# A change to a kernel

A Trainium2 kernel in raw Bass. Each change is traced through the code before it is run; then its result is given, and at the end why.

## The inputs

From the reference program:

~~~python
kernel_name = 'mk_adaln_ffn_d2_seqx_r4_87d449'
~~~

The reference program's inputs, by name, type and shape:

~~~text
x: float32 [64, 64, 1024]
cond_128: float32 [64, 128]
fside_S_0: float32 [64]
L0_cond_weight: float32 [64, 16, 9]
L0_cond_c_weight: float32 [64, 128]
L0_ffn_weight: float32 [1024, 1024]
L1_cond_W0: float32 [128, 128]
L1_cond_b0: float32 [128]
L1_cond_W1: float32 [128, 128]
L1_cond_b1: float32 [128]
L1_cond_W2: float32 [128, 8]
L1_cond_b2: float32 [8]
L1_cond_weight: float32 [8, 64, 64, 1]
L1_cond_bias_k: float32 [8, 64]
L1_ffn_W: float32 [1024, 1024]
L1_ffn_b: float32 [1024]
L1_ffn_A: float32 [1024, 32]
L1_ffn_Bmat: float32 [32, 1024]
L1_ffn_LiMEs: float32 [8, 32]
~~~

## The kernel

This version passes the check below. Parts that the changes do not touch are left out, as marked.

~~~python
from contextlib import ExitStack
import numpy as np
import concourse.bass as bass
from concourse import mybir
F32 = mybir.dt.float32
F16 = mybir.dt.float16
BF16 = mybir.dt.bfloat16
U32 = mybir.dt.uint32
I32 = mybir.dt.int32
ALU = mybir.AluOpType
ACT = mybir.ActivationFunctionType
AX = mybir.AxisListType
P = 128
B, CH, L = 64, 64, 1024
GRP, CG = 4, 16
TAPS = 9
PH = 8
MB = L // PH
MW = MB + 1
NT = B // 2
NL = L // P
HALF = L // 2
NK, HID = 8, 128
R, E = 32, 8
ZR = R + E
# ... lines 26 to 28 left out
ZW = 64 + ZR
QMAX = 127.0
HALF_BIAS = 1536.0
MAGIC = 12582912.0 + 0x6600
# ... lines 33 to 40 left out
PACK = {}
PACK_W = 0
for _name, _n in (("condT", B), ("w_ctx", GRP * P), ("fside", GRP), ("mw0", HID), ("mw1", HID), ("mw2", NK), ("mb01", 2), ("mb2", NK),
                  ("w8", NL * E), ("a", NL * R), ("limes", R), ("mixb", CH), ("limes4", 4 * R)):
    PACK[_name] = slice(PACK_W, PACK_W + _n)
    PACK_W += _n
PACK_1 = PACK["w8"].start
def program(nc, x, x_phases, conv_taps, pack, w_nat, w_rows, w_q, mix_w, w_b, b_ffn, out):
    ctx = ExitStack()
    with ctx:
        ctx.enter_context(nc.allow_non_contiguous_dma(reason="small weights"))
        def sb(name, shape, dt):
            return ctx.enter_context(nc.sbuf_tensor(name, shape, dt))
        sems = {}
        def sem(name):
            if name not in sems:
                sems[name] = ctx.enter_context(nc.semaphore(name))
            return sems[name]
        def wait(eng, name, val):
            if val > 0:
                eng.wait_ge(sem(name), val)
        ffn_wT = sb("ffn_wT", [P, 2, NL, L], F16)
        wq_nat = ffn_wT[:, :, :, :].rearrange("p a c l -> p (a c l)").bitcast(F32)
# ... lines 64 to 70 stand in the diff
        mixT = sb("mixT", [P, NT, P], F32)
        mix_flat = mixT[:, :, :].rearrange("p a t -> p (a t)").bitcast(F16)
        zT = sb("zT", [P, NTOK], F32)
        agg = zT[:, 0:CH * 32].rearrange("b (i o) -> b i o", i=CH)
        x_in = sb("x_in", [P, 3, L], F32)
        x_ph = sb("x_ph", [P, 3, GRP * 2 * MW], F32)
        yb = sb("yb", [P, 2, 8, MB], F32)
        yv = sb("yv", [P, 8, MB], F32)
        yq_both = sb("yq_both", [P, 2, L], BF16)
        yq = yv[:, :, :].bitcast(F16).rearrange("p s (m w) -> p s m w", w=2)[:, :, :, 0]
        yqT = yq_both[:, :, :].rearrange("p a (s m) -> p a s m", s=PH)
        f_both = sb("f_both", [P, 2, L], F16)
        f16 = f_both[:, 0, :]
        abs_junk = f_both[:, 1, :].bitcast(BF16)
        x1 = sb("x1", [P, 2, L], F32)
        wst = sb("wst", [P, 2, L], F32)
        wsc_b = sb("wsc_b", [P, L], F32)
        bias_b = sb("bias_b", [P, L], F32)
        wsum_b = sb("wsum_b", [P, L], F32)
        row_bias = sb("row_bias", [P, L], F32)
        b_rank = row_bias[0:R, :]
        ident = sb("ident", [P, P], F32)
        identb = sb("identb", [P, P], BF16)
# ... lines 94 to 96 left out
        conv_w = sb("conv_w", [P, GRP, 16 * CG], F32)
        pk = sb("pk", [P, PACK_W], F32)
# ... lines 99 to 101 left out
        ybias = sb("ybias", [P, B, GRP], F32)
        agg_b = sb("agg_b", [B, CH], F32)
# ... lines 104 to 106 left out
        b_ends = sb("b_ends", [P, 2, NL], F16)
        h0 = sb("h0", [HID, B], F32)
        h1 = sb("h1", [HID, B], F32)
# ... lines 110 to 119 stand in the diff
        z_w = sb("z_w", [P, NL, ZW], F16)
        z_col = sb("z_col", [P, 1], F32)
        scal = sb("scal", [P, 1], F32)
# ... lines 123 to 136 left out
        chanmax_rep = sb("chanmax_rep", [8, PH, CG], F32)
        yscale = sb("yscale", [P, 8], F32)
        yinv = sb("yinv", [P, 8], F32)
# ... lines 140 to 149 left out
        b_parts = sb("b_parts", [3 * R + 5, L], F16)
# ... lines 151 to 164 left out
        gate = yb[:, 0, :, :].rearrange("p n (j e) -> p n j e", e=E)
        top8 = yv[:, 0, :].rearrange("p (j e) -> p j e", e=E)
        gateT = wsc_b[:, 0:P]
        ps = ctx.enter_context(nc.psum_tensor("ps", [P, 8 * 512], F32))
        def bank(n, k=1):
            return ps[:, n * 512:(n + k) * 512]
        ps_conv, ps_mix, ps_tr, ps_small, ps_dense = bank(0, 2), bank(2, 2), bank(4), bank(5), bank(6, 2)
        ps_trh = ps_tr.bitcast(F16)
        ps_g = bank(2, 4)
        agg_dram = nc.dram_tensor("agg_scratch", [2, B, CH, 32], F32, kind="Internal").ap()
        ends_dram = nc.dram_tensor("ends_scratch", [3, NT, P], F16, kind="Internal").ap()
        rows_dram = nc.dram_tensor("rows_scratch", [4, L], F16, kind="Internal").ap()
        aggb_dram = nc.dram_tensor("aggb_scratch", [B * CH], F32, kind="Internal").ap()
        x1_dram = nc.dram_tensor("x1_scratch", [NT, P, L], F32, kind="Internal").ap()
        x2_dram = nc.dram_tensor("x2_scratch", [KEPT, P, L], F32, kind="Internal").ap()
        def acc_bank(t, h):
# ... lines 181 to 186 stand in the diff
            return bank(6 + h) if n % 2 == 0 else bank(h)
        def delta_bank(n, h):
            return bank(2 + 2 * (n % 2) + h)
        def pair_banks(j):
            return bank(6 + j % 2), bank(0), bank(7 - j % 2)
        def x2_slot(n):
            return (KEPT + n) % RING
        def xb(n):
            s = n % NXB
            if s == 0:
                return x_ph[:, 2, 0:L]
            if s < 4:
                return x_in[:, s - 1, :]
            return x1[:, s - 4, :] if s < 6 else wst[:, s - 6, :]
        stage_b = (row_bias[:, :], conv_w[:, :, :].rearrange("p g n -> p (g n)"))
        def t_stage(q, r):
            return wst[:, r, :] if q % 2 == 0 else stage_b[r]
        t_homes = (x_ph[:, :, :].rearrange("p s n -> p (s n)")[:, 0:2 * L].bitcast(F16), wqT_flat[:, NTOK:2 * NTOK],
                   mix_flat[:, 0:4 * L], mix_flat[:, 4 * L:8 * L])
# ... lines 206 to 217 left out
        def _(sp):
            def load_wq(o):
                sp.dma_start(wq_nat[:, o * L:(o + 1) * L], w_q[o * P:(o + 1) * P, :]).then_inc(sem(f"wq_loaded{o}"), 16)
            def load_phases(t):
                wait(sp, "conv_ready", t - 2)
                sp.dma_start(x_ph[:, t % 3, :], x_phases[t]).then_inc(sem(f"ph_loaded{t % 3}"), 16)
# ... lines 224 to 226 left out
            load_wq(0)
            sp.dma_start(pk[:, 0:PACK_1], pack[:, 0:PACK_1]).then_inc(sem("pack1_loaded"), 16)
            load_wq(1)
# ... lines 230 to 240 stand in the diff
            sp.dma_start(bias_flat[:, :], b_ffn.rearrange("(p n) -> p n", n=NL)).then_inc(sem("flat_loaded"), 16)
            load_wq(6)
            load_wq(7)
            load_x(0)
            load_phases(2)
            load_x(1)
            sp.dma_start(b_rank, w_b).then_inc(sem("b_loaded"), 16)
            load_phases(3)
            load_x(2)
            sp.wait_ge(sem("agg_ready"), 4)
            for h in range(2):
                sp.dma_start(agg_dram[h], agg[h * B:(h + 1) * B]).then_inc(sem("scratch_saved"), 16)
            sp.wait_ge(sem("scratch_saved"), 32)
            sp.wait_ge(sem("mixT_zeroed"), 2)
            for h in range(2):
                for e in range(2):
                    sp.dma_start(mixT[e * CH:(e + 1) * CH, :, e * CH + 32 * h:e * CH + 32 * h + 32],
                                 agg_dram[h].rearrange("(t e) i o -> e i t o", e=2)[e]).then_inc(sem("mixT_loaded"), 16)
            sp.wait_ge(sem("agg_b_ready"), 1)
            sp.dma_start(aggb_dram.rearrange("(b o) -> b o", o=CH), agg_b[:, :]).then_inc(sem("scratch_saved"), 16)
            sp.wait_ge(sem("scratch_saved"), 48)
            sp.dma_start(zT[64:ZW, :], aggb_dram.rearrange("(a n) -> a n", a=1).to_broadcast([ZR, NTOK])).then_inc(sem("agg_b_loaded"), 16)
            sp.dma_start(mixb_row[:, :], aggb_dram.rearrange("(t p) -> t p", p=P)).then_inc(sem("agg_b_loaded"), 16)
            def save_x1(t):
                wait(sp, "x1_ready", 2 * t + 2)
                sp.dma_start(x1_dram[t], x1[:, t % 2, :]).then_inc(sem(f"x1_saved{t % 2}"), 16)
# ... lines 267 to 317 left out
            for c in range(1, NT + 3):
# ... lines 319 to 332 left out
                if c == 2:
                    sp.dma_start(bias_b[:, :], b_ffn.rearrange("(a l) -> a l", a=1).to_broadcast([P, L])).then_inc(sem("bias_loaded"), 16)
# ... lines 335 to 369 left out
        def _(pe):
            mm, tr = nc.tensor.matmul, nc.tensor.transpose
            def wq_transposed(o):
                pe.wait_ge(sem("wq_rounded"), o + 1)
# ... lines 374 to 379 stand in the diff
                last.then_inc(sem("wqT_psum"), 1)
            def wq_scales_out(h):
                pe.wait_ge(sem("wq_rounded"), 4 * h + 4)
# ... lines 383 to 401 stand in the diff
                xp = x_ph[:, t % 3, :].rearrange("p (g b m) -> p g b m", g=GRP, b=2)
                lo, hi = slice(0, P // 2), slice(P // 2, P)
                here, there = slice(0, MB), slice(1, MW)
                def part(g, o, k, w, view, first=False, last=False):
                    return mm(ps_conv[o, g * 2 * MB:(g + 1) * 2 * MB], conv_w[k, g, w.start + o.start:w.start + o.stop], xp[k, g, :, view],
                              start=first, stop=last, skip_group_check=True)
                for g in range(GRP):
                    if g == 2 and t > 3:
                        wait(pe, "f_ready", 2 * t - 4)
                    part(g, lo, slice(0, P), slice(P, 2 * P), here, first=g % 2 == 0)
                    part(g, hi, slice(0, P), slice(0, P), there, first=g % 2 == 0)
                for g in range(2):
                    part(g, lo, hi, slice(0, P), there, last=g == 1)
                    part(g + 2, lo, lo, slice(0, P), there, last=g == 1)
                    part(g, hi, lo, slice(P, 2 * P), here, last=g == 1)
                    last = part(g + 2, hi, hi, slice(P, 2 * P), here, last=g == 1)
                last.then_inc(sem("conv_ready"), 1)
            def z_done(c):
                return max(2 * (c // 2) - 4, 0)
            def row_total(t):
                wait(pe, "x1sum_ready", t + 1)
                wait(pe, "yinv_ready", min(t + 3, NT))
                wait(pe, "bound_ready", 2 * t - 1 if t > NT - 3 else 0)
                top = x1sum[:, t % 2:t % 2 + 1].bitcast(BF16)[:, 1:2]
                mm(ps_small[:, 140:141], ones_b[:, :], top, start=True, stop=True).then_inc(sem("total_psum"), 1)
            def tokens_out(t):
                wait(pe, "yv_ready", t + 1)
                wait(pe, "yqT_ready", t)
                if t == 0:
                    pe.wait_ge(sem("agg_ready"), 4)
                for s in range(8):
                    last = tr(ps_trh[:, s * P:(s + 1) * P], yq[:, s, :], identh[:, :])
                last.then_inc(sem("yqT_psum"), 1)
            def mix(t):
                if t == 0:
                    pe.wait_ge(sem("mixT_loaded"), 64)
                wait(pe, "x1_ready", 2 * t + 2)
                wait(pe, "lo_ready", 2 * t)
                for k in range(NL):
                    for j in range(2):
                        for e in range(2):
                            b, l = slice(e * CH, (e + 1) * CH), k * P + j * 64
                            last = mm(bank(2 + e)[j * 64:(j + 1) * 64, k * CH:(k + 1) * CH], x1[b, t % 2, l:l + 64], mixT[b, t, b],
                                      start=True, stop=True)
                last.then_inc(sem("mix_ready"), 2)
            def int_product(t, h, lo=0, hi=PH):
                if lo == 0:
                    wait(pe, "yqT_ready", t + 1)
                    wait(pe, "f_ready", 2 * t - 1 + h)
                    if t == 0:
                        pe.wait_ge(sem("wqT_ready"), 4 * h + 4)
                        pe.wait_ge(sem("wsc_ready"), h + 1)
                    elif h == 1:
                        wait(pe, "yb_ready", min(t + 3, NT))
                    if t >= NT - 2:
                        pe.wait_ge(sem("yb_ready"), NT)
                for p in range(lo, hi):
                    last = mm(acc_bank(t, h), yqT[:, t % 2, p, :], wqT[:, p, h * HALF:(h + 1) * HALF], start=p == 0, stop=p == PH - 1)
                if hi == PH:
                    last.then_inc(sem("acc_ready"), 1)
            def max_rows(t):
                wait(pe, "rowmax_ready", t + 1)
                wait(pe, "bound_ready", 2 * (t - 3) + 1)
                tr(ps_small[0:8, 0:P], rowmax[:, :], ident[:, :]).then_inc(sem("rowmaxT_ready"), 1)
            def max_back(t):
                wait(pe, "chanmax_ready", t + 1)
                tr(ps_small[:, 128:136], chanmax_rep[:, :, :].rearrange("p a c -> p (a c)"), ident[0:8, 0:8]).then_inc(sem("max_psum"), 1)
            def z_bias_sums():
                pe.wait_ge(sem("z_w_ready"), 1)
                for n, c in ((0, 0), (1, 64)):
                    for k in range(NL):
                        last = mm(bank(7)[64:ZW, 0:1], z_w[:, k, c:c + ZR], ones16[:, 0:1],
                                  start=n == 0 and k == 0, stop=n == 1 and k == NL - 1)
                last.then_inc(sem("z_col_psum"), 1)
            def rank_pair(t):
# ... lines 477 to 480 left out
                if t >= NT - 4:
                    pe.wait_ge(sem("yqT_ready"), NT)
                s = t % RING
                rank = rank_bank(t)
                for k in range(NL):
                    mm(rank[0:ZW, 0:2 * P], z_w[:, k, :], x2_cols[:, s:s + 2, 0, k, :], start=k == 0, stop=False, skip_group_check=True)
                for k in range(NL):
                    o = 64 * (k % 2)
                    last = mm(rank[o:o + ZR, 0:2 * P], z_w[:, k, 0:ZR], x2_cols[:, s:s + 2, 1, k, :],
                              start=False, stop=k >= NL - 2, skip_group_check=True)
                last.then_inc(sem("z_psum"), 1)
            anchors = zT.rearrange("p (j a e) -> p j a e", a=P, e=2)
            def logits_out(j):
                wait(pe, "z_ready", 2 * j + 2)
                if j == 0:
                    pe.wait_ge(sem("gate_w_ready"), 1)
                    pe.wait_ge(sem("limesT_ready"), 1)
                o = 256 + j * 2 * E
                return mm(ps_small[:, o:o + 2 * E], anchors[0:ZR, j, :, 1], gate_w[:, :], start=True, stop=True)
            def dense(n, h, lo=0, hi=NL):
                if lo == 0:
# ... lines 502 to 512 left out
                for k in range(lo, hi):
                    for i, (a, w) in enumerate(((0, 0), (0, 1), (1, 0))):
                        last = mm(o, x2_cols[:, x2_slot(n), a, k, :], ffn_wT[:, w, k, h * HALF:(h + 1) * HALF],
                                  start=k == 0 and i == 0, stop=k == NL - 1 and i == 2)
                if hi == NL:
                    last.then_inc(sem("dense_ready"), 1)
            def warm(n):
                for _ in range(n):
                    mm(bank(3)[:, 0:P], identb[:, :], identb[:, :], start=True, stop=True)
            pe.wait_ge(sem("ident_ready"), 2)
            warm(24)
            pe.wait_ge(sem("pack1_loaded"), 16)
            for g in range(GRP):
                last = mm(ps_small[:, 128 + g * B:128 + (g + 1) * B], pk[:, PACK["w_ctx"]][:, g * P:(g + 1) * P],
# ... lines 527 to 563 stand in the diff
            pe.wait_ge(sem("yinv_ready"), 2)
            tr(ps_small[0:7, 160:288], s_max[:, :], ident[:, :]).then_inc(sem("s_top_psum"), 1)
            conv(2)
            pe.wait_ge(sem("s_top_ready"), 1)
            mm(ps_small[:, 300:307], s_top[:, 0:1].to_broadcast([7, P]), ident[0:7, 0:7], start=True, stop=True).then_inc(sem("s_top_psum"), 1)
            int_product(0, 1)
            tokens_out(1)
            pe.wait_ge(sem("s_scale_ready"), 1)
            max_rows(2)
            max_back(2)
# ... lines 574 to 579 left out
            for c in range(3, NT):
                conv(c)
                mix(c - 3)
                if c == W_BOUND + 1:
                    wait(pe, "yinv_ready", c)
                    pe.wait_ge(sem("w_top_ready"), 1)
                    mm(ps_small[:, 300:301], w_top[:, 0:1].to_broadcast([1, P]), ident[0:1, 0:1], start=True, stop=True).then_inc(sem("w_top_psum"), 1)
# ... lines 587 to 590 left out
                int_product(c - 2, 0, 0, 4)
                row_total(c - 3)
                int_product(c - 2, 0, 4, 8)
                int_product(c - 2, 1, 0, 3)
# ... lines 595 to 602 left out
                if c == W_BOUND:
                    pe.wait_ge(sem("w_max_ready"), 1)
                    wait(pe, "yinv_ready", c + 1)
                    tr(ps_small[0:1, 160:288], w_max[:, :], ident[:, :]).then_inc(sem("w_top_psum"), 1)
# ... lines 607 to 610 left out
                if c == W_TURN:
                    pe.wait_ge(sem("w_sum_ready"), NL)
                    tr(rank_bank(0)[0:NL, 256:256 + P], w_sum[:, :], ident[:, :]).then_inc(sem("w_top_psum"), 1)
# ... lines 614 to 619 left out
            int_product(NT - 2, 1)
            dense(0, 1, 0, 5)
            mix(NT - 2)
            int_product(NT - 1, 0)
            int_product(NT - 1, 1)
# ... lines 625 to 641 left out
            tr(ps_small[0:2, 0:P], gmx[:, 0:2], ident[:, :]).then_inc(sem("g_top_psum"), 1)
            dense(2, 0, 3, 6)
            pe.wait_ge(sem("g_top_ready"), 1)
            mm(ps_small[:, 128:130], g_top[:, 0:1].to_broadcast([2, P]), ident[0:2, 0:2], start=True, stop=True).then_inc(sem("g_top_psum"), 1)
            dense(2, 0, 6, 8)
            dense(2, 1)
            dense(3, 0, 0, 3)
            pe.wait_ge(sem("gate_ready"), 1)
            tr(ps_g[:, 0:P], gate[:, 7, :, :].rearrange("p j e -> p (j e)"), ident[:, :]).then_inc(sem("gateT_psum"), 1)
            dense(3, 0, 3, 8)
            pe.wait_ge(sem("gateT_ready"), 1)
            for i in range(4):
                for k in range(4):
                    q = slice(k * 32, (k + 1) * 32)
                    last = mm(bank(2 + k)[0:R, i * P:(i + 1) * P], limes_n[q, i, :], gateT[q, :], start=True, stop=True)
            last.then_inc(sem("pmix_psum"), 1)
            dense(3, 1)
            dense(4, 0)
            pe.wait_ge(sem("z_max_ready"), 4)
            tr(ps_small[0:NT, 0:R], z_max[:, :], ident[0:R, 0:R]).then_inc(sem("z_top_psum"), 1)
            dense(4, 1, 0, 4)
            pe.wait_ge(sem("z_top_ready"), 1)
            for i in range(2):
                last = mm(ps_small[:, 128 + i * NT:128 + (i + 1) * NT], z_col4[:, i:i + 1].to_broadcast([NT, P]), ident[0:NT, 0:NT], start=True, stop=True)
            last.then_inc(sem("z_top_psum"), 1)
            dense(4, 1, 4, 8)
            def delta(n):
# ... lines 669 to 675 left out
                for h in range(2):
                    last = mm(delta_bank(n, h), z_parts[:, t * P:(t + 1) * P], b_parts[:, h * HALF:(h + 1) * HALF], start=True, stop=True)
                last.then_inc(sem("delta_ready"), 1)
# ... lines 679 to 686 left out
            def product(b, left, right, fresh):
                for k in range(4):
                    for i, (a, w) in enumerate(((0, 0), (0, 1), (1, 0))):
                        last = mm(b, left(a, k), right(w, k), start=fresh and k == 0 and i == 0, stop=k == 3 and i == 2, skip_group_check=True)
                last.then_inc(sem("prod_ready"), 1)
# ... lines 692 to 733 left out
        @block.scalar
        def _(act):
            A = nc.scalar.activation
# ... lines 737 to 750 stand in the diff
                wait(act, "x1sum_ready", t)
                wait(act, "w_abs_ready", min(t + 3 - W_ABS, NL))
                wait(act, "w_sum_ready", min(t + 3 - W_SUMS, NL))
                A(abs_junk[:, :], x1[:, t % 2, :], ACT.Abs, accum_out=x1sum[:, t % 2:t % 2 + 1]).then_inc(sem("x1sum_ready"), 1)
            def tokens_sb(t):
# ... lines 756 to 762 stand in the diff
                    wait(act, "t_ready", 2 * t + 2)
                    if t >= RING:
                        act.wait_ge(sem("z_psum"), (t - RING) // 2 + 1)
                        act.wait_ge(sem(f"x2_moved{t % RING}"), 16 * (t // RING))
                A(x2_cols[:, t % RING, 0, :, h * CH:(h + 1) * CH], bank(2 + h).rearrange("p (c t) -> p c t", c=NL),
                  ACT.Copy, scale=t_up[:, t % 4:t % 4 + 1]).then_inc(sem("hi_ready"), 1)
            def scale_rows(t):
# ... lines 770 to 776 stand in the diff
                act.wait_ge(sem("x1sum_ready"), k + W_ABS - 2)
                A(abs_junk[:, :], wst[:, k % 2, :], ACT.Abs, accum_out=w_part[:, k:k + 1]).then_inc(sem("w_abs_ready"), 1)
            def w_sums(k):
                act.wait_ge(sem("ws_loaded"), 16 * (k + 1))
                act.wait_ge(sem("x1sum_ready"), k + W_SUMS - 2)
                A(abs_junk[:, :], row_bias[:, :], ACT.Copy, accum_out=w_sum[:, k:k + 1]).then_inc(sem("w_sum_ready"), 1)
            def w_high(k):
                act.wait_ge(sem("w_scale_ready"), 2)
                act.wait_ge(sem(f"w_loaded{k % 2}"), 16 * ((NL + k) // 2 + 1))
                A(ffn_wT[:, 0, k, :], wst[:, k % 2, :], ACT.Copy, scale=w_up[:, 0:1]).then_inc(sem("w_hi_ready"), 1)
            def t_scale(q, rs=(0, 1)):
                act.wait_ge(sem(f"t_loaded{q % 2}"), 32 * (q // 2 + 1))
                for r in rs:
                    A(t_stage(q, r), t_stage(q, r), ACT.Copy, scale=w_up[:, 0:1]).then_inc(sem("t_scaled"), 1)
            def t_high(q):
# ... lines 792 to 798 left out
                for r in range(2):
                    A(t_home(q)[:, 0, r, :], t_stage(q, r), ACT.Copy).then_inc(sem("t_hi_ready"), 1)
            def normalized(n):
# ... lines 802 to 805 left out
                A(cols, cols, ACT.Copy, scale=ratio[:, t:t + 1]).then_inc(sem("norm_ready"), 1)
            def s_high(j):
# ... lines 808 to 814 left out
                for i in (1, 0):
                    act.wait_ge(sem("s_sum_ready"), 6 * j + (4 if i else 6))
                    A(s_home(j, i)[:, :, 0, :], x_sum(i)[:, :].rearrange("p (s n) -> p s n", s=2), ACT.Copy).then_inc(sem("s_hi_ready"), 1)
            def z_bias(k):
# ... lines 819 to 822 left out
                A(cols, cols, ACT.Copy, scale=z_col[64:ZW, :]).then_inc(sem("z_bias_ready"), 1)
            mb01 = pk[:, PACK["mb01"]]
            act.wait_ge(sem("mlp_psum"), 1)
            A(h0[:, :], bank(2)[:, 0:B], ACT.Gelu, bias=mb01[:, 0:1]).then_inc(sem("h_act"), 1)
            act.wait_ge(sem("mlp_psum"), 2)
# ... lines 828 to 856 stand in the diff
            scale_rows(2)
            act.wait_ge(sem("s_scale_ready"), 2)
            act.wait_ge(sem("z_w_zeroed"), 1)
            A(z_w[:, :, 0:R], pk[:, PACK["a"]].rearrange("p (k r) -> p k r", k=NL), ACT.Copy, scale=s_up[:, 1:2]).then_inc(sem("rank_hi_ready"), 1)
            A(z_w[:, :, R:ZR], pk[:, PACK["w8"]].rearrange("p (k r) -> p k r", k=NL), ACT.Copy, scale=s_up[:, 0:1]).then_inc(sem("rank_hi_ready"), 1)
            for c in range(3, NT):
# ... lines 863 to 873 left out
                if c == 4:
                    act.wait_ge(sem("z_col_psum"), 1)
                    A(z_col[64:ZW, :], bank(7)[64:ZW, 0:1], ACT.Copy).then_inc(sem("z_col_ready"), 1)
                if 4 <= c < 8:
                    z_bias(c - 4)
                if c == 8:
                    act.wait_ge(sem("b_loaded"), 16)
                    for n in (0, 2):
                        A(b_parts[n * R:(n + 1) * R, :], b_rank, ACT.Copy, scale=s_up[0:R, 3:4]).then_inc(sem("rank_hi_ready"), 1)
                tokens_sb(c - 1)
                scale_rows(c)
# ... lines 885 to 901 left out
            A(gate[:, 3], gate[:, 2], ACT.Exp).then_inc(sem("gate_exp_ready"), 1)
            act.wait_ge(sem("gate_in_ready"), 2)
            A(gate[:, 5], gate[:, 5], ACT.Exp, scale=-2.0).then_inc(sem("gate_exp_ready"), 1)
# ... lines 905 to 907 left out
            A(gateT, bank(2)[:, 0:P], ACT.Copy).then_inc(sem("gateT_ready"), 1)
            t_high(3)
            def z_high(i, k):
                act.wait_ge(sem("z_scaled"), i + 1)
                for n in range(2):
                    A(z_parts[n * R:(n + 1) * R, k * 1024:(k + 1) * 1024], zT[0:R, k * 1024:(k + 1) * 1024], ACT.Copy).then_inc(sem("z_high"), 1)
# ... lines 914 to 946 left out
            store(NT - 1, slice(HALF, L), 5)
            store(NT - 2, parts=6)
            store(NT - 1, slice(0, HALF))
# ... lines 950 to 952 left out
        def _(pool):
            g = nc.gpsimd
            g.memset(ident[:, :], 0.0).then_inc(sem("ident_zero"), 1)
            g.memset(identb[:, :], 0.0).then_inc(sem("ident_zero"), 1)
            g.memset(identh[:, :], 0.0).then_inc(sem("ident_zero"), 1)
            pool.wait_ge(sem("ident_zero"), 3)
# ... lines 959 to 966 stand in the diff
            g.memset(ones_b[:, :], 1.0)
            g.memset(z_w[:, :, :], 0.0).then_inc(sem("z_w_zeroed"), 1)
            pool.wait_ge(sem("z_w_zeroed"), 1)
# ... lines 970 to 973 left out
            def add_layer0(t, h):
# ... lines 975 to 980 left out
                s = slice(h * HALF, (h + 1) * HALF)
                g.tensor_tensor(x1[:, t % 2, s], x_in[:, t % 3, s], f16[:, s], ALU.add).then_inc(sem("x1_ready"), 1)
# ... lines 983 to 988 left out
            def t_sums(q):
                pool.wait_ge(sem("t_scaled"), 2 * q + 2)
                r0, r1 = t_stage(q, 0), t_stage(q, 1)
                lo, hi = slice(0, HALF), slice(HALF, L)
                for i, (o, a, b) in enumerate(((r0[:, lo], r0[:, hi], r0[:, lo]), (r0[:, hi], r1[:, hi], r0[:, hi]),
                                               (r1[:, hi], r1[:, hi], r0[:, lo]), (r1[:, lo], r1[:, lo], r1[:, hi]))):
# ... lines 995 to 1000 left out
            def x_sums(j):
                for i in range(2):
# ... lines 1003 to 1007 left out
                    hi, lo = (x2_cols[:, x2_slot(n), a, :, :].rearrange("p c t -> p (c t)") for a in range(2))
                    g.tensor_tensor(x_sum(i)[:, :], hi, lo, ALU.add).then_inc(sem("s_sum_ready"), 1)
            def s_sums(j):
                pool.wait_ge(sem("s_sum_ready"), 6 * j + 2)
                a, b = x_sum(0), x_sum(1)
                lo, hi = slice(0, HALF), slice(HALF, L)
# ... lines 1014 to 1047 left out
        def _(dve):
            v = nc.vector
            chain = [0]
            def link(ins):
                chain[0] += 1
                ins.then_inc(sem("vector_chain"), 1)
                dve.wait_ge(sem("vector_chain"), chain[0])
            dve.wait_ge(sem("ident_ready"), 2)
# ... lines 1056 to 1061 stand in the diff
                v.tensor_reduce(wq_max[:, o:o + 1], wq_nat[:, o * L:(o + 1) * L], AX.X, ALU.max, apply_absolute_value=True).then_inc(sem("wq_max_ready"), 1)
            def wq_scales(o):
                dve.wait_ge(sem("wq_max_ready"), o + 1)
# ... lines 1065 to 1068 left out
            def wq_round(o):
                dve.wait_ge(sem("wq_inv_ready"), o + 1)
                s = wq_nat[:, o * L:(o + 1) * L]
                v.tensor_scalar(s, s, wq_inv[:, o:o + 1], MAGIC, ALU.mult, ALU.add).then_inc(sem("wq_rounded"), 1)
            def channel_bias():
                dve.wait_ge(sem("ctx_psum"), 1)
                link(v.tensor_tensor(ybias[:, :, :].rearrange("p b g -> p g b"), ps_small[:, 128:128 + GRP * B].rearrange("p (g b) -> p g b", g=GRP),
                                pk[:, PACK["fside"]].unsqueeze(2).to_broadcast([P, GRP, B]), ALU.add))
            def attention_logits():
                dve.wait_ge(sem("mlp_psum"), 3)
                v.tensor_tensor(att[:, :], bank(2)[0:B, 128:128 + NK], pk[0:B, PACK["mb2"]], ALU.add).then_inc(sem("att_logits_ready"), 1)
                dve.wait_ge(sem("att_logits_ready"), 1)
                v.tensor_reduce(att_s[:, 0:1], att[:, :], AX.X, ALU.max, negate=True).then_inc(sem("att_logits_ready"), 1)
            def attention():
# ... lines 1083 to 1089 stand in the diff
                dve.wait_ge(sem("flat_loaded"), 48)
                dve.wait_ge(sem("agg_b_ready"), 1)
                for n, src in enumerate((pk[:, PACK["w8"]], pk[:, PACK["a"]], pk[0:E, PACK["limes"]], b_flat[:, :], bias_flat[:, :],
                                         agg_b[:, :], kw_flat[:, :])):
                    v.tensor_reduce(s_max[0:{2: E, 5: B}.get(n, P), n:n + 1], src, AX.X, ALU.max, apply_absolute_value=True).then_inc(sem("s_max_ready"), 1)
# ... lines 1095 to 1102 left out
            def rank_weights():
                dve.wait_ge(sem("rank_hi_ready"), 2)
                v.scalar_tensor_tensor(z_w[:, :, 64:64 + R], pk[:, PACK["a"]].rearrange("p (k r) -> p k r", k=NL), s_up[:, 1:2],
                                       z_w[:, :, 0:R], ALU.mult, ALU.subtract)
                v.scalar_tensor_tensor(z_w[:, :, 64 + R:64 + ZR], pk[:, PACK["w8"]].rearrange("p (k r) -> p k r", k=NL), s_up[:, 0:1],
                                       z_w[:, :, R:ZR], ALU.mult, ALU.subtract).then_inc(sem("z_w_ready"), 1)
            def delta_weights():
                dve.wait_ge(sem("rank_hi_ready"), 4)
                v.scalar_tensor_tensor(b_parts[R:2 * R, :], b_rank, s_up[0:R, 3:4], b_parts[0:R, :], ALU.mult, ALU.subtract).then_inc(sem("b_parts_ready"), 1)
                v.tensor_scalar(limes_n[:, :, :].rearrange("p i r -> p (i r)"), pk[:, PACK["limes4"]], s_up[:, 2:3], 2.0 ** -(TOP + 1), ALU.mult, ALU.mult).then_inc(sem("b_parts_ready"), 1)
            def conv_bias(t):
                wait(dve, "conv_ready", t + 1)
                wait(dve, "yv_ready", t - 1)
                v.tensor_tensor(yb[:, t % 2, :, :].rearrange("p (b g) m -> p b g m", b=2), ps_conv.rearrange("p (g b m) -> p b g m", g=GRP, b=2),
                                ybias[:, 2 * t:2 * t + 2, :].unsqueeze(3).to_broadcast([P, 2, GRP, MB]), ALU.add).then_inc(sem("yb_ready"), 1)
            def row_max(t):
                wait(dve, "yb_ready", t + 1)
                wait(dve, "rowmaxT_ready", t)
                v.tensor_reduce(rowmax[:, :], yb[:, t % 2, :, :], AX.X, ALU.max, apply_absolute_value=True).then_inc(sem("rowmax_ready"), 1)
            def chan_max(t):
                wait(dve, "rowmaxT_ready", t + 1)
                wait(dve, "max_psum", t)
                link(v.tensor_reduce(chanmax[:, :], ps_small[0:8, 0:P].rearrange("p (a c) -> p c a", a=PH), AX.X, ALU.max))
                v.tensor_tensor(chanmax_rep[:, :, :], ps_small[0:8, 0:P].rearrange("p (a c) -> p a c", a=PH),
                                chanmax[:, :].unsqueeze(1).to_broadcast([8, PH, CG]), ALU.max).then_inc(sem("chanmax_ready"), 1)
            def scales(t):
                wait(dve, "max_psum", t + 1)
                v.tensor_scalar(yscale[:, :], ps_small[:, 128:136], 1.0 / QMAX, 1e-30, ALU.mult, ALU.max).then_inc(sem("yscale_ready"), 1)
                v.tensor_tensor_reduce(tok_junk[:, :], ps_small[:, 128:136], set_mask[:, :], scale=1.0 / QMAX, scalar=0.0,
                                       op0=ALU.mult, op1=ALU.add, accum_out=tok_scale[:, t % 4:t % 4 + 1]).then_inc(sem("tok_scale_ready"), 1)
                wait(dve, "yscale_ready", t + 1)
                wait(dve, "tok_scale_ready", t + 1)
                wait(dve, "yv_ready", t)
                v.reciprocal(yinv[:, :], yscale[:, :]).then_inc(sem("yinv_ready"), 1)
# ... lines 1137 to 1199 left out
            wq_round(0)
            wq_inverse(1)
            channel_bias()
            wq_round(1)
            attention_logits()
            attention()
            wq_maxima(2)
            wq_scales(2)
            conv_bias(0)
# ... lines 1209 to 1238 stand in the diff
            layer0(0, 0)
            dve.wait_ge(sem("s_top_psum"), 1)
            v.tensor_reduce(s_top[:, :], ps_small[0:7, 160:288], AX.X, ALU.max).then_inc(sem("s_top_ready"), 1)
            conv_bias(2)
            small_scales()
            row_max(2)
            layer0(0, 1)
            chan_max(2)
            scales(2)
            rank_weights()
            for c in range(3, NT):
# ... lines 1250 to 1255 left out
                conv_bias(c)
                row_max(c)
# ... lines 1258 to 1267 left out
                chan_max(c)
# ... lines 1269 to 1321 left out
            v.tensor_tensor(lg, lg, gsm[:, 0, :].unsqueeze(2).to_broadcast([P, NJ, E]), ALU.subtract).then_inc(sem("gate_in_ready"), 1)
# ... lines 1323 to 1326 left out
            for j in range(NJ):
                last = v.max(top8[:, j, :], pr[:, j, :])
            link(last)
            v.tensor_tensor(mk, pr, top8[:, :, 1:2].to_broadcast([P, NJ, E]), ALU.subtract).then_inc(sem("gate_in_ready"), 1)
# ... lines 1331 to 1337 left out
            v.tensor_tensor(gt, wt, gsm[:, 5, :].unsqueeze(2).to_broadcast([P, NJ, E]), ALU.mult).then_inc(sem("gate_ready"), 1)
# ... lines 1339 to 1364 left out
            def ends():
                dve.wait_ge(sem("agg_b_loaded"), 32)
                v.tensor_scalar(row_ends[:, 0, :], mixb_row[:, :], z_col4[:, 3:4], None, ALU.mult).then_inc(sem("row_ends_ready"), 1)
                v.tensor_scalar(row_ends[:, 2, :], z_col4[:, 2:3].to_broadcast([NT, P]), s_down[0:NT, 4:5], None, ALU.mult).then_inc(sem("row_ends_ready"), 1)
                dve.wait_ge(sem("row_ends_ready"), 2)
                v.scalar_tensor_tensor(row_ends[:, 1, :], mixb_row[:, :], z_col4[:, 3:4], row_ends[:, 0, :], ALU.mult, ALU.subtract).then_inc(sem("row_ends_ready"), 1)
            def z_scale(k):
                zk = zT[0:R, k * 1024:(k + 1) * 1024].rearrange("p (t c) -> p t c", c=P)
                v.tensor_tensor(zk, zk, z_up[0:R, 8 * k:8 * k + 8].unsqueeze(2).to_broadcast([R, 8, P]), ALU.mult).then_inc(sem("z_scaled"), 1)
# ... lines 1374 to 1493 left out
~~~

## The check

Each version is built for the chip and then run in the instruction-level simulator with its race detector on. The run must end, and the outputs must be finite and agree with the reference within bounds. A version can fail by a data race, a semaphore race, a deadlock, NaN or inf, wrong values, a read of memory that it has not written, or a refusal by the build. The simulator fills memory that was never written with NaN and refuses most reads of bytes that still belong to an earlier tile.

## Change 1, to the kernel above

~~~diff
--- before.py
+++ after.py
@@ -64,7 +64,7 @@
         ring = sb("ring", [P, RING, L], F32)
         ring_flat = ring[:, :, :].rearrange("p s l -> p (s l)")
         x2_cols = ring_flat.bitcast(F16).rearrange("p (s h c t) -> p s h c t", s=RING, h=2, c=NL)
-        kw = ring_flat[0:NK, 2 * L:6 * L]
+        kw = [ring_flat[32 * g:32 * g + NK, 2 * L:3 * L] for g in range(4)]
         wqT = sb("wqT", [P, PH, L], BF16)
         wqT_flat = wqT[:, :, :].rearrange("p a l -> p (a l)").bitcast(F16)
         z_parts = wqT_flat[0:3 * R + 5, 0:NTOK]
@@ -110,10 +110,9 @@
         att = sb("att", [B, NK], F32)
         att_e = sb("att_e", [B, NK], F32)
         att_s = sb("att_s", [B, 4], F32)
-        attT = sb("attT", [NK, B], F32)
+        att4 = sb("att4", [B, 4, 32], F32)
+        attT = sb("attT", [4 * 32, B], F32)
         set_mask = sb("set_mask", [P, 8], F32)
-        magic = sb("magic", [P, 1], F32)
-        neg_half_bias = sb("neg_half_bias", [P, 1], F32)
         wq_max = sb("wq_max", [P, NL], F32)
         wq_scale = sb("wq_scale", [P, NL], F32)
         wq_inv = sb("wq_inv", [P, NL], F32)
@@ -181,6 +180,8 @@
             if t == 0:
                 return bank(2 + h)
             return bank(6) if h == 0 and t < NT - 2 else bank(h)
+        def agg_bank(g):
+            return bank((6, 7, 3, 4)[g])
         def rank_bank(t):
             return bank(7) if t < NT - 4 else ps_tr
         def dense_bank(n, h):
@@ -230,11 +231,13 @@
             load_phases(0)
             sp.dma_start(conv_w[:, :, :], conv_taps).then_inc(sem("conv_w_loaded"), 16)
             load_wq(2)
-            sp.dma_start(kw, mix_w.rearrange("k o i a -> k (o i a)")).then_inc(sem("kw_loaded"), 16)
+            load_phases(1)
             load_wq(3)
+            for g in range(4):
+                sp.dma_start(kw[g].rearrange("k (h n) -> k h n", h=2),
+                             mix_w.rearrange("k (h g o) i a -> g k h (o i a)", h=2, g=4)[g]).then_inc(sem("kw_loaded"), 16)
             sp.dma_start(pk[:, PACK_1:PACK_W], pack[:, PACK_1:PACK_W]).then_inc(sem("pack2_loaded"), 16)
             load_wq(4)
-            load_phases(1)
             load_wq(5)
             sp.dma_start(b_flat[:, :], w_b.rearrange("r (a l) -> (r a) l", a=4)).then_inc(sem("flat_loaded"), 16)
             sp.dma_start(kw_flat[:, :], mix_w.rearrange("k o i a -> (k o i a)").rearrange("(p n) -> p n", p=P)).then_inc(sem("flat_loaded"), 16)
@@ -374,6 +377,8 @@
                 if o == 0:
                     pe.wait_ge(sem("ident_ready"), 3)
                 wait(pe, "wqT_ready", o - 1)
+                if o == 3:
+                    pe.wait_ge(sem("agg_ready"), 2)
                 q = wq_nat[:, o * L:(o + 1) * L].bitcast(F16).rearrange("p (m e w) -> p e m w", e=PH, w=2)
                 for e in range(PH):
                     last = tr(bank(6 + o % 2).bitcast(F16)[:, e * P:(e + 1) * P], q[:, e, :, 0], identh[:, :])
@@ -383,19 +388,19 @@
                 pe.wait_ge(sem("agg_ready"), 4)
                 if h == 0:
                     pe.wait_ge(sem("agg_b_ready"), 1)
+                    pe.wait_ge(sem("limesT_ready"), 1)
                 for o in range(4 * h, 4 * h + 4):
                     last = mm(ps_mix[:, o * P:(o + 1) * P], wq_scale[:, o:o + 1].to_broadcast([P, P]), ident[:, :], start=True, stop=True)
                 last.then_inc(sem("wsc_psum"), 1)
-            def agg_weights(j):
-                if j >= 2:
-                    pe.wait_ge(sem("agg_ready"), j - 1)
-                else:
-                    pe.wait_ge(sem("attT_ready"), 1)
-                    pe.wait_ge(sem("kw_loaded"), 16)
+            def agg_weights():
+                pe.wait_ge(sem("attT_ready"), 1)
+                pe.wait_ge(sem("kw_loaded"), 64)
+                pe.wait_ge(sem("wqT_ready"), 3)
                 for h in range(2):
-                    o = 32 * h + 8 * j
-                    last = mm(bank(3 + j % 2)[h * B:(h + 1) * B, :], attT[:, :], kw[:, o * CH:(o + 8) * CH], start=True, stop=True)
-                last.then_inc(sem("agg_psum"), 1)
+                    for g in range(4):
+                        last = mm(agg_bank(g)[h * B:(h + 1) * B, :], attT[32 * g:32 * g + NK, :], kw[g][:, h * 512:(h + 1) * 512], start=True, stop=True)
+                        if h:
+                            last.then_inc(sem("agg_psum"), 1)
             def conv(t):
                 wait(pe, f"ph_loaded{t % 3}", 16 * (t // 3 + 1))
                 wait(pe, "yb_ready", t)
@@ -527,37 +532,37 @@
                           pk[:, PACK["condT"]], start=True, stop=True)
             last.then_inc(sem("ctx_psum"), 1)
             mm(bank(2)[:, 0:B], pk[:, PACK["mw0"]], pk[:, PACK["condT"]], start=True, stop=True).then_inc(sem("mlp_psum"), 1)
+            warm(4)
             pe.wait_ge(sem("h_act"), 1)
             mm(bank(2)[:, 64:64 + B], pk[:, PACK["mw1"]], h0[:, :], start=True, stop=True).then_inc(sem("mlp_psum"), 1)
+            warm(4)
             pe.wait_ge(sem("h_act"), 2)
             mm(bank(2)[0:B, 128:128 + NK], h1[:, :], pk[:, PACK["mw2"]], start=True, stop=True).then_inc(sem("mlp_psum"), 1)
+            warm(8)
             pe.wait_ge(sem("conv_w_loaded"), 16)
             conv(0)
             wq_transposed(0)
             pe.wait_ge(sem("att_ready"), 1)
-            tr(bank(2)[0:NK, 192:192 + B], att[:, :], ident[0:B, 0:B]).then_inc(sem("mlp_psum"), 1)
+            tr(bank(2)[:, 192:192 + B], att4[:, :, :].rearrange("b g k -> b (g k)"), ident[0:B, 0:B]).then_inc(sem("mlp_psum"), 1)
             wq_transposed(1)
-            warm(16)
+            warm(12)
             max_rows(0)
+            wq_transposed(2)
+            max_back(0)
             conv(1)
-            max_back(0)
-            agg_weights(0)
-            agg_weights(1)
-            wq_transposed(2)
+            agg_weights()
             pe.wait_ge(sem("pack2_loaded"), 16)
-            mm(bank(2)[0:B, 256:256 + CH], attT[:, :], pk[0:NK, PACK["mixb"]], start=True, stop=True).then_inc(sem("mlp_psum"), 1)
+            mm(bank(2)[0:B, 256:256 + CH], attT[0:NK, :], pk[0:NK, PACK["mixb"]], start=True, stop=True).then_inc(sem("mlp_psum"), 1)
             tr(bank(2)[0:R, 384:384 + E], pk[0:E, PACK["limes"]], ident[0:E, 0:E]).then_inc(sem("mlp_psum"), 1)
-            agg_weights(2)
-            agg_weights(3)
+            max_rows(1)
             wq_transposed(3)
+            tokens_out(0)
             wq_transposed(4)
-            max_rows(1)
-            tokens_out(0)
-            wq_scales_out(0)
             max_back(1)
             wq_transposed(5)
+            wq_scales_out(0)
+            int_product(0, 0)
             wq_transposed(6)
-            int_product(0, 0)
             wq_transposed(7)
             wq_scales_out(1)
             pe.wait_ge(sem("s_max_ready"), 7)
@@ -737,14 +742,14 @@
             def wq_out(o):
                 act.wait_ge(sem("wqT_psum"), o + 1)
                 A(wqT[:, :, o * P:(o + 1) * P], bank(6 + o % 2).bitcast(F16).rearrange("p (e c) -> p e c", e=PH),
-                  ACT.Identity, bias=neg_half_bias[:, 0:1]).then_inc(sem("wqT_ready"), 1)
+                  ACT.Copy, bias=-HALF_BIAS).then_inc(sem("wqT_ready"), 1)
             def wsc_out(h):
                 act.wait_ge(sem("wsc_psum"), h + 1)
                 A(wsc_b[:, h * HALF:(h + 1) * HALF], bank(2 + h), ACT.Copy).then_inc(sem("wsc_ready"), 1)
             def agg_out(j):
                 act.wait_ge(sem("agg_psum"), j + 1)
                 A(agg[:, :, 8 * j:8 * j + 8].rearrange("b i o -> b o i"),
-                  bank(3 + j % 2).rearrange("b (o i) -> b o i", o=8), ACT.Copy).then_inc(sem("agg_ready"), 1)
+                  agg_bank(j).rearrange("b (o i) -> b o i", o=8), ACT.Copy).then_inc(sem("agg_ready"), 1)
             def row_sums(t):
                 wait(act, "x1_ready", 2 * t + 2)
                 wait(act, "total_psum", t - 1)
@@ -756,7 +761,7 @@
                 wait(act, "yqT_psum", t + 1)
                 wait(act, "acc_ready", 2 * (t - 1))
                 A(yqT[:, t % 2, :, :].rearrange("m p (s c) -> m s p c", s=8),
-                  ps_trh.rearrange("m (s p c) -> m s p c", s=8, p=PH), ACT.Identity, bias=neg_half_bias[:, 0:1]).then_inc(sem("yqT_ready"), 1)
+                  ps_trh.rearrange("m (s p c) -> m s p c", s=8, p=PH), ACT.Copy, bias=-HALF_BIAS).then_inc(sem("yqT_ready"), 1)
             def high(t, h):
                 wait(act, "mix_ready", 2 * t + 1 + h)
                 if h == 0:
@@ -770,7 +775,7 @@
                 wait(act, "yinv_ready", t + 1)
                 wait(act, "yqT_psum", t)
                 for s in range(8):
-                    last = A(yv[:, s, :], yb[:, t % 2, s, :], ACT.Identity, scale=yinv[:, s:s + 1], bias=magic[:, 0:1])
+                    last = A(yv[:, s, :], yb[:, t % 2, s, :], ACT.Copy, scale=yinv[:, s:s + 1], bias=MAGIC)
                 last.then_inc(sem("yv_ready"), 1)
             def w_abs(k):
                 act.wait_ge(sem(f"w_loaded{k % 2}"), 16 * (k // 2 + 1))
@@ -828,29 +833,28 @@
             A(h1[:, :], bank(2)[:, 64:64 + B], ACT.Gelu, bias=mb01[:, 1:2]).then_inc(sem("h_act"), 1)
             act.wait_ge(sem("att_logits_ready"), 2)
             A(att_e[:, :], att[:, :], ACT.Exp, bias=att_s[:, 0:1]).then_inc(sem("att_exp_ready"), 1)
-            act.wait_ge(sem("ident_ready"), 5)
             wq_out(0)
             act.wait_ge(sem("mlp_psum"), 4)
-            A(attT[:, :], bank(2)[0:NK, 192:192 + B], ACT.Copy).then_inc(sem("attT_ready"), 1)
+            A(attT[:, :], bank(2)[:, 192:192 + B], ACT.Copy).then_inc(sem("attT_ready"), 1)
             wq_out(1)
+            wq_out(2)
+            scale_rows(0)
             agg_out(0)
             agg_out(1)
-            scale_rows(0)
-            wq_out(2)
+            agg_out(2)
+            agg_out(3)
             act.wait_ge(sem("mlp_psum"), 5)
             act.wait_ge(sem("mlp_psum"), 6)
             A(agg_b[:, :], bank(2)[0:B, 256:256 + CH], ACT.Copy).then_inc(sem("agg_b_ready"), 1)
             act.wait_ge(sem("gate_w_zeroed"), 1)
             A(gate_w[0:R, E:2 * E], bank(2)[0:R, 384:384 + E], ACT.Copy).then_inc(sem("limesT_ready"), 1)
-            agg_out(2)
-            agg_out(3)
             wq_out(3)
+            tokens_sb(0)
             wq_out(4)
-            tokens_sb(0)
+            wq_out(5)
             wsc_out(0)
-            wq_out(5)
+            scale_rows(1)
             wq_out(6)
-            scale_rows(1)
             wq_out(7)
             wsc_out(1)
             tokens_sb(1)
@@ -959,8 +963,6 @@
             for m in (ident, identb, identh):
                 g.affine_select(out=m[:, :], in_=m[:, :], compare_op=ALU.not_equal, fill=1.0, base=0,
                                 pattern=[[-1, P]], channel_multiplier=1).then_inc(sem("ident_ready"), 1)
-            g.memset(neg_half_bias[:, :], -HALF_BIAS).then_inc(sem("ident_ready"), 1)
-            g.memset(magic[:, :], MAGIC).then_inc(sem("ident_ready"), 1)
             def mixT_zero(e):
                 g.memset(mixT[e * CH:(e + 1) * CH, :, (1 - e) * CH:(2 - e) * CH], 0.0).then_inc(sem("mixT_zeroed"), 1)
             g.memset(ones16[:, :], 1.0)
@@ -1056,6 +1058,7 @@
             v.memset(gate_w[:, :], 0.0).then_inc(sem("gate_w_zeroed"), 1)
             dve.wait_ge(sem("gate_w_zeroed"), 1)
             v.tensor_copy(gate_w[R:ZR, 0:E], ident[R:ZR, R:ZR]).then_inc(sem("gate_w_ready"), 1)
+            link(v.memset(att4[:, :, :], 0.0))
             link(v.tensor_reduce(set_mask[:, :], ident[:, :].rearrange("p (s c) -> p s c", c=CG), AX.X, ALU.add))
             def wq_maxima(o):
                 dve.wait_ge(sem(f"wq_loaded{o}"), 16)
@@ -1083,7 +1086,7 @@
                 dve.wait_ge(sem("att_exp_ready"), 1)
                 link(v.tensor_reduce(att_s[:, 1:2], att_e[:, :], AX.X, ALU.add))
                 link(v.reciprocal(att_s[:, 2:3], att_s[:, 1:2]))
-                v.tensor_scalar(att[:, :], att_e[:, :], att_s[:, 2:3], None, ALU.mult).then_inc(sem("att_ready"), 1)
+                v.tensor_scalar(att4[:, :, 0:NK], att_e[:, :].unsqueeze(1).to_broadcast([B, 4, NK]), att_s[:, 2:3], None, ALU.mult).then_inc(sem("att_ready"), 1)
             def small_maxima():
                 link(v.memset(s_max[:, :], 0.0))
                 dve.wait_ge(sem("pack2_loaded"), 16)
@@ -1209,30 +1212,30 @@
             wq_inverse(2)
             row_max(0)
             wq_round(2)
+            chan_max(0)
             wq_maxima(3)
             wq_scales(3)
-            chan_max(0)
+            scales(0)
             wq_inverse(3)
+            wq_round(3)
             wq_maxima(4)
-            wq_round(3)
             wq_scales(4)
-            scales(0)
+            conv_bias(1)
             wq_inverse(4)
+            row_max(1)
+            wq_round(4)
             wq_maxima(5)
-            wq_round(4)
             wq_scales(5)
-            conv_bias(1)
+            chan_max(1)
             wq_inverse(5)
-            row_max(1)
             wq_round(5)
+            scales(1)
             wq_maxima(6)
             wq_scales(6)
             wq_inverse(6)
-            chan_max(1)
             wq_round(6)
             wq_maxima(7)
             wq_scales(7)
-            scales(1)
             wq_inverse(7)
             small_maxima()
             wq_round(7)
~~~

### Trace

1. The diff, hunk by hunk.
- `kw` changes from 8 partitions × 4L of `ring_flat` to four views at partitions 32g..32g+7, columns 2L:3L.
- `att4` [64,4,32] is new, `attT` becomes [128,64], and `magic` and `neg_half_bias` go.
- `agg_bank(g)` gives banks 6, 7, 3, 4.
- SP: `load_phases(1)` moves earlier, and four kw DMAs bring `kw_loaded` to 64.
- PE: `wq_transposed(3)` waits `agg_ready` 2, `wq_scales_out(0)` waits `limesT_ready`, and `agg_weights()` becomes one block. `warm` calls are added and the start-up is reordered.
- ACT: `Identity` with a pointer bias becomes `Copy` with a constant bias; `agg_out` reads the new banks; order changes.
- Pool: two memsets and their `ident_ready` increments go.
- DVE: `att4` memset, a broadcast write of `att4`, and reordered start-up.

2. Do the kw indices still match? The source `"k (h g o) i a -> g k h (o i a)"` with h=2, g=4 leaves o=8, so each [g] is [8,2,512]. The destination is [8, 2·512] viewed as [8,2,512]. Output channel is 32h+8g+o, the old `o = 32 * h + 8 * j`. `agg_out(j)` writes `agg[:, :, 8*j:8*j+8]` with h in the partition half, so the layout is unchanged. Partitions come from dim 0 alone, as the Trainium skill requires. Four DMAs × 16 = 64, and the one wait is for 64, so no partial count can satisfy it.

3. Does the new kw area meet another user? Its columns lie within the old range 2L:6L, but partitions 32–103 are new. Printed users are `x2_cols` slots; slot 2 is first written by `high(2, ...)`. That is on ACT after `agg_out(3)`, which waited `agg_psum` 4, so every kw read is complete. The homes of `b_flat` and `kw_flat` are in left-out lines; nothing printed puts them here.

4. Is `attT` fully written, and with proper operands? `link(v.memset(att4[:, :, :], 0.0))` completes before later DVE work. `attention` then writes columns 0:8 of each of four groups and increments `att_ready`, which PE awaits. The transpose takes [64,128] to `bank(2)[:,192:256]` on 128 partitions, with a 64×64 identity. ACT copies all 128 rows. `attT[32*g:32*g+NK]` therefore holds the weights at partitions 0, 32, 64, 96, matching `kw[g]`. The mix-bias product uses `attT[0:NK]` with `pk[0:NK]`, both at 0.

5. Are the aggregate matmuls legal and apart? K=8 at starts 0/32/64/96 and M=64 at output 0 or 64 are permitted tile positions; N=512 fp32 is exactly one bank. The Trainium skill warns that different row tiles must not write one PSUM bank together. Here row tile g always writes `agg_bank(g)`, so banks 6, 7, 3, 4 each have one row tile. h=0 and h=1 use different partition halves. The increments are on the h=1 matmuls, and the skill states matmuls complete in program order, so `agg_psum` = j+1 covers both halves of bank j.

6. Are those banks free beforehand? Banks 6 and 7 held transposes 0, 2 and 1; `wait_ge(sem("wqT_ready"), 3)` covers all three ACT reads. Bank 3 had only `warm`, which nobody reads. Bank 4 had no printed user yet.

7. Are they released before reuse?
- Bank 7: `wq_transposed(3)` waits `agg_ready` 2, past `agg_out(1)`.
- Bank 6: `wq_transposed(4)` follows that and waits `wqT_ready` 3.
- Bank 4: `tokens_out(0)` waits `agg_ready` 4.
- Bank 3: `wq_scales_out(1)` waits `agg_ready` 4.
While ACT reads bank 6, PE may write bank 7: different banks.

8. Bank 2 is crowded. The mix-bias matmul follows the `attT_ready` wait, so ACT's read of columns 192:256 is over. ACT waits `mlp_psum` 5 and 6 before reading either result. `wq_scales_out(0)` now waits for both `agg_b_ready` and `limesT_ready`; `agg_ready` 4 now precedes those reads. `int_product(0, 0)` uses bank 2 and waits `wsc_ready` 1. Each handover closes.

9. Does bank 5 survive the new DVE order? `max_back(0)` waits `chanmax_ready` 1, after both `chan_max(0)` reads (the first linked). `max_rows(1)` waits `rowmax_ready` 2; `row_max(1)` comes after `scales(0)`, which waited for its own two reads. `max_back(1)` waits `chanmax_ready` 2. `s_max` transpose waits `yinv_ready` 2, after `scales(1)`. No overlap.

10. Can the start-up deadlock? PE: `max_rows(0)` needs `row_max(0)`; transpose 2 needs `wq_round(2)`, before DVE's `chan_max(0)`; `max_back(0)` then lets `scales(0)` run. `conv(1)` needs `yb_ready` 1. `agg_weights` needs `wq_out(2)`, placed before `scale_rows(0)` on ACT. `scale_rows(0)` needs `yinv_ready` 1, already obtainable. Then `agg_out(0..3)` run without further PE steps.

11. Continuing: DVE `conv_bias(1)` needs `conv(1)`; `chan_max(1)` needs `max_rows(1)`, which PE issues ahead of transpose 3. Transpose 3 needs `wq_round(3)`, before `chan_max(1)`. Transpose 4 needs `wq_round(4)`, also before it. ACT runs `wq_out(3)`, `tokens_sb(0)`, `wq_out(4)`, matching PE's order. `max_back(1)` frees `scales(1)`, whose `yv_ready` 1 comes from `scale_rows(0)`. Transpose 5, `wq_scales_out(0)` and `int_product(0, 0)` match `wq_out(5)` then `wsc_out(0)`. Transpose 6 needs `wqT_ready` 5 and `wq_round(6)`; 7 needs 6 and `wq_round(7)`. `small_maxima` before it awaits `agg_b_ready`, already given. No cycle.

12. Do the removed `ident_ready` increments starve a wait? The `act.wait_ge(sem("ident_ready"), 5)` is removed with them. The printed waits are 2 and 3, and three selects supply them. Left-out lines could hold another; none is printed.

13. Is `Copy` with a constant bias right? The skill says ACTIVATE computes `func(scale * in + bias)`, with scale and bias as immediates or pointers, and one fused rounding. MAGIC = 12609024 is exact in fp32, so the low half still carries fp16 1536+q. `scale=yinv[:, s:s+1]` on `Copy` matches the form in `high`. -1536 gives integers within ±127, exact in bf16. The Trainium skill notes special operand handling for Copy without detail, a residual risk; nothing contradicts the formula.

14. The moved `load_phases(1)` has no positive wait and targets `x_ph` slot 1, with one increment of `ph_loaded1` as before. The extra `warm` calls write bank 3 only, before `agg_weights`, on the same engine.

15. No fault was found. The riskiest new access is the aggregate matmuls into banks 6 and 7, shared with the weight transposes; `wait_ge(sem("wqT_ready"), 3)` and `wait_ge(sem("agg_ready"), 2)` close it. The residual doubts are the `Copy` bias and unseen views of the ring. The forecast is a pass.

Verdict before the run: it passes the check (chance of passing: 84 in 100).

### Result

The version passed the check. It also gave the right result on a Trainium2 chip.

## Why change 1 passed

A near version failed with a data race:

~~~text
PsumBankConflict: PSUM bank conflict (core 0): PE WRITE(ps) and the earlier Activation READ(ps) both use PSUM bank 2, partitions 0-31, and nothing orders them: the earlier instruction is Activation instruction #21 and engine PE is only synchronized with Activation instructions through #20.
Prior Instruction I-4568 : ACT Activation wait:S[gate_w_zeroed]>=1 out=[dt.float32@gate_w_set+8:[[16, 32], [1, 8]]] in=[dt.float32@ps_set+1408:[[4096, 32], [1, 8]], 0, 1, 0] func=ActivationFunctionType.Copy  update:S[limesT_ready]++1
[cut]
~~~

From that version to this one (the hunks that bear on the fault; 11 others are left out):

~~~diff
--- before.py
+++ after.py
@@ -389,4 +389,5 @@
                 if h == 0:
                     pe.wait_ge(sem("agg_b_ready"), 1)
+                    pe.wait_ge(sem("limesT_ready"), 1)
                 for o in range(4 * h, 4 * h + 4):
                     last = mm(ps_mix[:, o * P:(o + 1) * P], wq_scale[:, o:o + 1].to_broadcast([P, P]), ident[:, :], start=True, stop=True)
~~~

The easiest break is PSUM bank 2 in the reordered start-up. The `limes` transpose writes `bank(2)[0:R, 384:384 + E]`; ACT copies it into `gate_w` and increments `limesT_ready`. `wq_scales_out(0)` then writes columns 0 to 511 of `ps_mix`, which is all of bank 2.

Before the change, `agg_out(2)` and `agg_out(3)` followed that copy on ACT, so the wait for `agg_ready` 4 covered it. Now all four `agg_out` calls come before it, and `agg_ready` 4 and `agg_b_ready` 1 both say nothing about the later copy. The added `pe.wait_ge(sem("limesT_ready"), 1)` orders PE after it, as does the `wqT_ready` 4 that `wq_transposed(5)` awaits just before: `wq_out(3)` raises it after that copy.

The near version lacks that line. Its ACT order is not printed, but the read's number fits the four `agg_out` calls ahead of the copy: in that order the copy is ACT's 21st instruction. Its message names the ACT read that updates `limesT_ready`, bank 2, partitions 0-31, with PE synchronized only through #20 while the read is #21. That fits `agg_b_ready` as the last covered increment. The PE instruction is not named; it is likely the first matmul of `wq_scales_out(0)`. The rule comes from the message and the PSUM page: two engines on one bank and quadrant must be ordered.

The trace in hindsight. The forecast was right, for a sound reason. Step 8 bears on it: it found that `agg_ready` 4 "now precedes those reads" and named the `limesT_ready` wait. Step 15 ranked banks 6 and 7 as riskiest, while the near version failed on bank 2; the access it ranked lower was the fragile one.

The waits that step 11 gives for transposes 6 and 7, 5 and 6, are the code's o - 1.

The result settles the doubts on `Copy` with a constant bias and the ring views. Steps 3 and 12 rested partly on left-out lines.

To carry over. When copies out of a PSUM bank are reordered on ACT, recheck whether some semaphore count that PE awaits before rewriting the bank is still raised by the last read or by a later ACT copy, and if not add a wait that covers that read, such as one on its own semaphore.
